# Rescheduling of the normalisation, quantisation front, weight sums and final tile pair in a fused attention and ternary-FFN kernel

A Trainium2 kernel in raw Bass for eight cores, reviewed for correctness before it was run.

## The reference

~~~python
import numpy as np
import jax
import jax.numpy as jnp
def _softmax(x, axis=-1):
    return jax.nn.softmax(x, axis=axis)
def _gelu(x):
    return jax.nn.gelu(x, approximate=True)
def _silu(x):
    return jax.nn.silu(x)
def _sigmoid(x):
    return jax.nn.sigmoid(x)
def _layernorm(x, axis=-1, eps=1e-5):
    m = jnp.mean(x, axis=axis, keepdims=True)
    v = jnp.var(x, axis=axis, keepdims=True)
    return (x - m) / jnp.sqrt(v + eps)
def _scatter_add(tgt, idx, src, axis=0):
    return tgt.at[idx].add(src)
def _segment_sum(src, seg, n):
    return jax.ops.segment_sum(src, seg, n)
kernel_name = 'mk_seq_preln_d1_jaxref_1024_73b811'
def setup_inputs(seed: int = 0):
    np.random.seed(seed)
    _w = jnp.asarray
    def _L0_attn_setup():
        import jax, jax.numpy as jnp
        import numpy as np
        B, S, D = (2, 2048, 1024)
        H, DH = (16, 64)
        WINDOW = 128
        key = jax.random.key(seed)
        k1, k2, k3 = jax.random.split(key, 3)
        x = jax.random.normal(k1, (B, S, D), dtype=jnp.float32)
        w_qkv = jax.random.normal(k2, (D, 3 * D), dtype=jnp.float32) * (1.0 / np.sqrt(D))
        w_out = jax.random.normal(k3, (D, D), dtype=jnp.float32) * (1.0 / np.sqrt(D))
        return {'x': x, 'w_qkv': w_qkv, 'w_out': w_out}
    _L0_attn_in = _L0_attn_setup()
    def _L0_ffn_setup():
        import jax, jax.numpy as jnp
        import numpy as np
        QB = 127.0
        EPS = 1e-05
        def _ste(x, q):
            return x + jax.lax.stop_gradient(q - x)
        def bitlinear(x, W, b):
            w_scale = jnp.clip(jnp.mean(jnp.abs(W)), EPS, None)
            Wq = _ste(W, jnp.clip(jnp.round(W / w_scale), -1.0, 1.0) * w_scale)
            x_scale = jnp.clip(jnp.max(jnp.abs(x), axis=-1, keepdims=True), EPS, None)
            xq = _ste(x, jnp.clip(jnp.round(x * (QB / x_scale)), -QB - 1.0, QB) * (x_scale / QB))
            return jnp.einsum('bnd,hd->bnh', xq, Wq) + b
        key = jax.random.key(seed)
        k0, k1, k2 = jax.random.split(key, 3)
        B, N, D = (8, 4096, 1024)
        H = int(D * 4.0)
        x = jax.random.normal(k0, (B, N, D), dtype=jnp.float32)
        W1 = jax.random.normal(k1, (H, D), dtype=jnp.float32) * 0.02
        b1 = jnp.zeros((H,), dtype=jnp.float32)
        W2 = jax.random.normal(k2, (D, H), dtype=jnp.float32) * 0.02
        b2 = jnp.zeros((D,), dtype=jnp.float32)
        return {'x': x, 'W1': W1, 'b1': b1, 'W2': W2, 'b2': b2}
    _L0_ffn_in = _L0_ffn_setup()
    _d = {
        "L0_attn_x": _L0_attn_in["x"],
        "L0_attn_w_qkv": _L0_attn_in["w_qkv"],
        "L0_attn_w_out": _L0_attn_in["w_out"],
        "L0_ffn_W1": _L0_ffn_in["W1"],
        "L0_ffn_b1": _L0_ffn_in["b1"],
        "L0_ffn_W2": _L0_ffn_in["W2"],
        "L0_ffn_b2": _L0_ffn_in["b2"],
    }
    _x0 = _d["L0_attn_x"]
    _d["L0_attn_x"] = jax.random.normal(jax.random.fold_in(jax.random.key(seed), 1), (16, 2048, 1024), dtype=_x0.dtype)
    del _x0
    return _d
def reference(L0_attn_x, L0_attn_w_qkv, L0_attn_w_out, L0_ffn_W1, L0_ffn_b1, L0_ffn_W2, L0_ffn_b2):
    def _L0_attn_ref(x, w_qkv, w_out):
        import jax, jax.numpy as jnp
        import numpy as np
        B, S, D = (2, 2048, 1024)
        H, DH = (16, 64)
        WINDOW = 128
        b, s, d = x.shape
        qkv = (x @ w_qkv).reshape(b, s, 3, H, DH)
        q, k, v = (qkv[:, :, 0], qkv[:, :, 1], qkv[:, :, 2])
        scale = 1.0 / np.sqrt(DH)
        scores = jnp.einsum('bihd,bjhd->bhij', q, k) * scale
        i = jnp.arange(s)[:, None]
        j = jnp.arange(s)[None, :]
        allowed = (j <= i) & (j > i - WINDOW)
        scores = jnp.where(allowed, scores, -jnp.inf)
        attn = jax.nn.softmax(scores, axis=-1)
        out = jnp.einsum('bhij,bjhd->bihd', attn, v).reshape(b, s, d)
        return out @ w_out
    def _L0_ffn_ref(x, W1, b1, W2, b2):
        import jax, jax.numpy as jnp
        import numpy as np
        QB = 127.0
        EPS = 1e-05
        def _ste(x, q):
            return x + jax.lax.stop_gradient(q - x)
        def bitlinear(x, W, b):
            w_scale = jnp.clip(jnp.mean(jnp.abs(W)), EPS, None)
            Wq = _ste(W, jnp.clip(jnp.round(W / w_scale), -1.0, 1.0) * w_scale)
            x_scale = jnp.clip(jnp.max(jnp.abs(x), axis=-1, keepdims=True), EPS, None)
            xq = _ste(x, jnp.clip(jnp.round(x * (QB / x_scale)), -QB - 1.0, QB) * (x_scale / QB))
            return jnp.einsum('bnd,hd->bnh', xq, Wq) + b
        h = bitlinear(x, W1, b1)
        h = jax.nn.gelu(h, approximate=False)
        return bitlinear(h, W2, b2)
    x = L0_attn_x
    x = x + _L0_attn_ref(_layernorm(x, axis=-1), L0_attn_w_qkv, L0_attn_w_out)
    x = x + _L0_ffn_ref(_layernorm(x, axis=-1), L0_ffn_W1, L0_ffn_b1, L0_ffn_W2, L0_ffn_b2)
    return x
~~~

## The kernel before

This version passed the check below.

Parts that the change does not touch are left out, as marked.

~~~python
import numpy as np
import ml_dtypes
from contextlib import ExitStack
import concourse.bass as bass
import concourse.mybir as mybir
from concourse.bass_utils import run_bass_kernel_spmd
F32 = mybir.dt.float32
BF16 = mybir.dt.bfloat16
F16 = mybir.dt.float16
F8 = mybir.dt.float8e4
AF = mybir.ActivationFunctionType
ALU = mybir.AluOpType
AX = mybir.AxisListType
B, S, D = 16, 2048, 1024
NCORES = 8
SEQ_PC = B // NCORES
T = 128
TPS = S // T
DC = D // 128
HN, DH = 16, 64
HF = 4096
NEG = -1.0e9
RND = 1536.0
RNW = 192.0
BIG = 3.0e38
_SB_BASE = 16640
_SB_TOP = 229376
# ... lines 28 to 33 left out
def _build(nt):
# ... lines 35 to 37 left out
    x_d = nc.dram_tensor("xc", [ntok, D], F32, kind="ExternalInput").ap()
    wqkv_d = nc.dram_tensor("wqkv", [D, 3 * D], F32, kind="ExternalInput").ap()
    wout_d = nc.dram_tensor("wout", [D, D], F32, kind="ExternalInput").ap()
    w1_d = nc.dram_tensor("w1t", [D, HF], F32, kind="ExternalInput").ap()
    w2_d = nc.dram_tensor("w2t", [HF, D], F32, kind="ExternalInput").ap()
    b1_d = nc.dram_tensor("b1", [HF], F32, kind="ExternalInput").ap()
    b2_d = nc.dram_tensor("b2", [D], F32, kind="ExternalInput").ap()
    identb_d = nc.dram_tensor("identb", [128, 128], BF16, kind="ExternalInput").ap()
    masks_d = nc.dram_tensor("masks", [128, 384], F32, kind="ExternalInput").ap()
    y_d = nc.dram_tensor("y", [ntok, D], F32, kind="ExternalOutput").ap()
    x1_d = nc.dram_tensor("x1sp", [ntok, D], F32, kind="Internal").ap()
# ... lines 49 to 91 left out
    PT = [sb("PT%d" % i, D, BF16) for i in range(2)]
# ... lines 93 to 120 left out
    HT = [sb("HT%d" % i, 2 * D, BF16, at=qT_at + i * 4096) for i in range(4)]
    SX = [sb("SX%d" % i, 2 * D, BF16, at=msc_at + i * 4096) for i in range(3)]
    X6 = sb("X6", 16 * 512, F8, at=PT_at)
    X1 = sb("X1", 16 * 512, F8, at=stg_at)
    with ExitStack() as ctx:
        def ps(name, n, dt):
            return ctx.enter_context(nc.psum_tensor(name, [128, n], dt)).ap()
# ... lines 128 to 132 left out
        SEMS = []
        def sem(name):
            s = _Sem(name)
            s.h = ctx.enter_context(nc.semaphore(name))
            SEMS.append(s)
            return s
        ESEM = {"pe": sem("sP"), "dve": sem("sV"), "act": sem("sA"),
# ... lines 140 to 152 left out
        QUEUE = {"pe": [], "dve": [], "act": [], "pool": [], "sp": []}
        def op(q, fn, waits=(), sig=True):
            s = ESEM[q] if sig else None
            QUEUE[q].append(([w for w in waits if w is not None], fn, s, 1))
            if s is None:
                return None
            s.n += 1
            return (s, s.n)
        def dma(q, out, in_, s, waits=()):
            QUEUE[q].append((
                [w for w in waits if w is not None],
                lambda e: e.dma_start(out=out, in_=in_), s, 16))
            s.n += 16
            return (s, s.n)
        def dma_tr(out, in_, s, waits=()):
            o = out.rearrange("p (c k) -> p c k", c=8)
            QUEUE["sp"].append((
                [w for w in waits if w is not None],
                lambda e: e.dma_start_transpose(out=o, in_=in_), s, 16))
            s.n += 16
# ... lines 173 to 177 left out
        def tr(out, in_, ident, waits=(), sig=False):
            return op("pe", lambda e: e.transpose(out=out, in_=in_,
                                                  identity=ident), waits, sig)
        def act(out, in_, func, waits=(), bias=None, scale=None, accum=None):
            kw = {}
            if bias is not None:
# ... lines 184 to 186 left out
            if accum is not None:
                kw["accum_out"] = accum
            return op("act", lambda e: e.activation(out=out, in_=in_, func=func,
                                                    **kw), waits)
        def ts(q, out, in0, s1, s2, op0, op1=None, waits=()):
# ... lines 192 to 219 left out
        def tok(*key):
            return tk.get(key if len(key) > 1 else key[0])
        tfree = [None, None]
        tturn = [0]
        def tbank():
            i = tturn[0]
            tturn[0] = 1 - i
            return i
        k1 = memset("pool", c_eps, 1e-5)
        k1 = memset("pool", c_rnd, RND)
        k1 = memset("pool", c_off, -RND)
        for c in fhc:
            k1 = memset("pool", c[:, 4:5], 1e-5)
        tk["konst"] = k1
        def load_x(t):
            s = t % 5
            tk["x", t] = dma("sp", xr[s], x_d[t * T:(t + 1) * T, :], d_x[s],
                             [tok("spill", t - 5), tok("sq", t - 5)])
        load_x(0)
        dma("sp", identb, identb_d, d_const)
        tk["cb"] = (d_const, d_const.n)
        pieces = []
# ... lines 242 to 252 left out
        def piece_load(i):
            src, dst, key = pieces[i]
            piece_ld[i] = dma("sp", wst[i % 16], src, d_wst[i % 16],
                              [tok("cast", i - 16)])
        def piece_cast(i):
            src, dst, key = pieces[i]
            w = [piece_ld[i]]
            if i >= 24:
                v = ts("pool", dst, wst[i % 16], 1.0, 0.0, ALU.mult, ALU.add, w)
                tk[key + ("v",)] = v
            elif i % 2 == 0:
                v = vcopy(dst, wst[i % 16], w)
                tk[key + ("v",)] = v
            else:
                v = act(dst, wst[i % 16], AF.Copy, w)
                tk[key + ("a",)] = v
            tk["cast", i] = v
        for i in range(8):
            piece_load(i)
            if i == 3:
                load_x(1)
        dma("sp", masks, masks_d, d_const, [tk["cb"]])
        tk["cm"] = (d_const, d_const.n)
        for i in range(8, 16):
            piece_load(i)
        def ln1_stats(t):
            x = xr[t % 5]
            c = lnc[t % 2]
            a = None
            for h in range(2):
                a = op("dve", lambda e, o=c[:, 6 * h:6 * h + 6],
                       i=x[:, h * 512:(h + 1) * 512]: e.bn_stats(out=o, in_=i),
                       [tok("x", t), tok("xln", t - 2), tok("ln", t - 2)])
            tk["mv", t] = op("dve", lambda e: e.bn_aggr(
                out=c[:, 12:14], in_=c[:, 0:12]), [a])
        def ln1_rstd(t):
            c = lnc[t % 2]
            b = act(c[:, 14:15], c[:, 13:14], AF.Ln,
                    [tok("mv", t), tok("konst")], bias=c_eps)
            b = act(c[:, 15:16], c[:, 14:15], AF.Exp, [b], scale=-0.5)
            tk["ln", t] = act(c[:, 16:17], c[:, 12:13], AF.Identity, [b],
                              scale=c[:, 15:16])
        def xln_(t):
            c = lnc[t % 2]
            tk["xln", t] = ts("pool", xln, xr[t % 5], c[:, 15:16], c[:, 16:17],
                              ALU.mult, ALU.subtract,
                              [tok("ln", t), tok("x", t),
                               tok("xlnT", t - 1)])
        def x_pe(t):
            b = tbank()
            for c in range(DC):
                tk["X", t] = tr(tb[b][:, c * 128:(c + 1) * 128],
                                xln[:, c * 128:(c + 1) * 128], identb,
                                [tok("xln", t), tfree[b], tok("cb")]
                                if c == 0 else (), sig=(c == DC - 1))
            tk["xlnT", t] = tfree[b] = act(xlnT[t % 2], tb[b], AF.Copy,
                                           [tok("X", t), tok("V", t - 2, 1)])
        def x_tr(t):
            tk["xlnT", t] = dma_tr(xlnT[t % 2], xln, d_xlnT[t % 2],
                                   [tok("xln", t), tok("V", t - 2, 1)])
        ffree = [None, None]
        def qk_pe(t, g, half):
            p = None
            w = [tok("xlnT", t), ffree[half], tok("w", g, "v"),
                 tok("w", g, "a")]
            for pr in range(4):
                col = g * D + (half * 4 + pr) * 128
# ... lines 320 to 326 left out
        def qk_ev(t, g, half):
            if g == 0:
                dst = qT[t % 2][:, half * 512:(half + 1) * 512]
            else:
                o = (t % 3) * D + half * 512
                dst = kT[:, o:o + 512]
            ffree[half] = act(dst, fb[half], AF.Copy,
                              [tok("QK"[g], t, half),
                               tok("S", 4 * (t - 2) + 3)])
# ... lines 336 to 356 left out
        def v_ev(t, half):
            ffree[half] = act(vh[t % 3][:, half * 512:(half + 1) * 512],
                              fb[half], AF.Copy,
                              [tok("V", t, half), tok("AV", 4 * (t - 2) + 3)])
            tk["vh", t, half] = ffree[half]
# ... lines 362 to 369 left out
        def s_pe(j):
# ... lines 371 to 374 left out
            for pp in range(2):
                pr = 2 * c + pp
                for o in range(2):
                    p = mm(sc[o][:, pp * 256:pp * 256 + n],
                           qT[t % 2][64 * o:64 * o + 64,
                                     pr * 128:(pr + 1) * 128],
                           keys_of(t, pr, 64 * o), True, True, w,
                           sig=(pp == 1 and o == 1))
                    w = ()
            tk["S", j] = p
        def ttr(j):
            t, c = j // 4, j % 4
            first = t % TPS == 0
            n = 128 if first else 256
            if first:
                m = masks[:, 128:256]
            elif t % 3 == 0:
                m = masks[:, 128:384]
            else:
# ... lines 394 to 513 left out
        def ln2_sum(t):
# ... lines 515 to 517 left out
            tk["nmean", t] = ts("dve", nmean[:, t:t + 1],
                                rsum[:, 2 * t:2 * t + 1], -1.0 / D, None,
                                ALU.mult, waits=[a])
        def ln2_sq(t):
            tk["sq", t] = act(junk, xr[t % 5], AF.Square,
                              [tok("R", t, 0), tok("R", t, 1),
                               tok("nmean", t), tok("sq", t - 1)],
                              bias=nmean[:, t:t + 1],
                              accum=ssq[:, t:t + 1])
        def spill(t):
            tk["spill", t] = dma("pool", x1_d[t * T:(t + 1) * T, :], xr[t % 5],
                                 d_sp[t % 5],
                                 [tok("R", t, 0), tok("R", t, 1)])
        def ln2_rstd(t0, t1):
            a = act(rstd2[:, t0:t1], ssq[:, t0:t1], AF.Ln,
                    [tok("sq", t1 - 1), tok("konst")], scale=1.0 / D,
                    bias=c_eps)
            a = act(rstd2[:, t0:t1], rstd2[:, t0:t1], AF.Exp, [a], scale=-0.5)
            for t in range(t0, t1):
                tk["rstd2", t] = a
# ... lines 538 to 555 left out
        for n in range(ntask):
            prior[n] = last_user.get(slot(n))
            last_user[slot(n)] = n
        def task_load(n):
            kind, i = tasks[n]
            k = slot(n)
            task_ld[n] = dma("sp", stg[k], task_src(kind, i), d_stg[k],
                             [tok("task", prior[n]), tok("w", 3, "a"),
                              tok("w", 3, "v")])
        def scale_sum(g):
            tk["wsum", g] = red(wsc[:, 10 + g:11 + g],
                                absc[:, 32 * g:32 * g + 32],
                                ALU.add, [tok("absa", g), tok("absv", g)])
        def scale_pe(g):
            b = tbank()
            p = mm(tbf[b][:, 0:1], ones, wsc[:, 10 + g:11 + g], True, True,
                   [tok("wsum", g), tfree[b], tok("ones")], sig=True)
            o = 5 * g
            a = ts("dve", wsc[:, o:o + 1], tbf[b][:, 0:1], 1.0 / (HF * D), 1e-5,
                   ALU.mult, ALU.max, [p])
            tfree[b] = a
            tk["rws", g] = recip(wsc[:, o + 1:o + 2], wsc[:, o:o + 1], [a])
            a = ts("dve", wsc[:, o + 3:o + 4], wsc[:, o:o + 1],
                   1.0 / 127.0, None, ALU.mult, waits=[a])
            tk["thr", g] = ts("dve", wsc[:, o + 4:o + 5], wsc[:, o + 3:o + 4],
                              -1.0, None, ALU.mult, waits=[a])
        def task_pool(n):
            kind, i = tasks[n]
            g = 0 if kind[1] == "1" else 1
            tk["task", n] = ts("pool", tern[i % 2], stg[slot(n)],
                               wsc[:, 5 * g + 1:5 * g + 2], RNW, ALU.mult,
                               ALU.add, [task_ld[n], tok("rws", g),
                                         tok("ternq", i % 2)])
        def task_run(n):
# ... lines 590 to 592 left out
            if kind[0] == "a":
                a = absc[:, 32 * g + i:32 * g + i + 1]
                if i % 2 == 0:
                    v = red(a, s, ALU.add, [task_ld[n]], absv=True)
                    tk["absv", g] = v
                else:
                    v = act(s, s, AF.Abs, [task_ld[n]], accum=a)
                    tk["absa", g] = v
                tk["task", n] = v
            else:
                if g == 0:
                    o = (i // 4) * HF + (i % 4) * D
                    dst = W1q[:, o:o + D]
                else:
                    dst = W2q[:, i * D:(i + 1) * D]
                w = tern[i % 2]
                v = ts("dve", w, w, RNW + 1.0, RNW - 1.0, ALU.min, ALU.max,
                       [tok("task", n)])
                v = op("dve", lambda e: e.tensor_scalar(
                    out=dst, in0=w, scalar1=-RNW, scalar2=None, op0=ALU.add,
                    saturate=False),
                    [v, tok("w", 3, "a"), tok("w", 3, "v")]
                    + [tok("task", k) for k in range(90, 96) if g == 1])
                tk["ternq", i % 2] = v
                tk["wq", g] = v
        def load_x1(t):
            s = t % 2
            w = ([tok("spill", nt - 5 + t), tok("sq", nt - 5 + t)] if t < 2
                 else [tok("xq", t - 2)])
            tk["x1", t] = dma("sp", x1f[s], x1_d[t * T:(t + 1) * T, :], d_x1[s],
                              [tok("spill", t)] + w)
        def load_xo(t):
            s = t % 2
            w = ([tok("spill", nt - 2 + t), tok("sq", nt - 2 + t)] if t < 2
                 else [tok("y", t - 2, 0), tok("y", t - 2, 1)])
            tk["xo", t] = dma("sp", x1o[s], x1_d[t * T:(t + 1) * T, :],
                              d_x1[2 + s], [tok("spill", t)] + w)
        b1s = [b1q] + [b1b[:, i * D:(i + 1) * D] for i in range(3)]
        def load_bias(i):
            if i == 4:
                tk["b2"] = dma("sp", b2b, b2_d.partition_broadcast(128),
                               d_bias[4], [tok("V", nt - 1, 1)])
                return
            w = [tok("V", nt - 1, 1)]
            if i == 0:
                w = [tok("ternq", 0), tok("ternq", 1)]
            tk["b1", i] = dma("sp", b1s[i],
                              b1_d[i * D:(i + 1) * D].partition_broadcast(128),
                              d_bias[i], w)
        def front_pool(t):
            x = x1f[t % 2]
            tk["xc", t] = ts("pool", x, x, 1.0, nmean[:, t:t + 1], ALU.mult,
                             ALU.add, waits=[tok("x1", t), tok("nmean", t)])
        def add_bias(t):
            x = x1o[t % 2]
            tk["xbias", t] = tt("pool", x, x, b2b, ALU.add,
                                [tok("b2"), tok("xo", t), tok("S5", t // 2)])
        def front_max(t):
            c = fqc[t % 2]
            a = red(c[:, 0:1], x1f[t % 2], ALU.max,
                    [tok("xc", t), tok("hb", t - 2, 7)], absv=True)
            a = ts("dve", c[:, 1:2], c[:, 0:1], rstd2[:, t:t + 1], 1e-5,
                   ALU.mult, ALU.max, [a, tok("rstd2", t)])
            r = recip(c[:, 2:3], c[:, 1:2], [a])
            r = ts("dve", c[:, 3:4], c[:, 2:3], rstd2[:, t:t + 1], 127.0,
                   ALU.mult, ALU.mult, [r])
            tk["sq1", t] = r
            tk["dq", t] = ts("dve", c[:, 4:5], c[:, 1:2], wsc[:, 3:4], None,
                             ALU.mult, waits=[a, tok("thr", 0)])
        def front_q(t):
            c = fqc[t % 2]
            a = ts("dve", xq, x1f[t % 2], c[:, 3:4], RND,
                   ALU.mult, ALU.add,
                   [tok("sq1", t), tok("xqT", t - 1) if t else tok("xlnT", nt - 1)])
            tk["xq", t] = ts("dve", xqb, xq, -RND, None, ALU.add, waits=[a])
        def xt(t):
            w = tok("W1", t - 2, 7) if t >= 2 else tok("V", nt - 2 + t, 1)
            tk["xqT", t] = dma_tr(xqT[t % 2], xqb, d_xt[t % 2],
                                  [tok("xq", t), w])
        ub = [sc[0], sc[1], fb[0], fb[1]]
        ufree = [None] * 4
# ... lines 674 to 685 left out
        def pre_gelu(t, u):
            c = fqc[t % 2]
            b = ubank(t, u)
            tk["hb", t, u] = ufree[b] = stt(
                hb[u % 4], ub[b], c[:, 4:5], b1s[u // 2][:, (u % 2) * 512:(u % 2 + 1) * 512],
                ALU.mult, ALU.add,
                [tok("W1", t, u), tok("dq", t), tok("b1", u // 2),
                 tok("V", nt - 1, 1),
                 tok("gelu", t, u - 4) if u >= 4 else tok("gelu", t - 1, u + 4)])
        def gelu(t, u):
            tk["gelu", t, u] = act(
                hbuf[:, u * 512:(u + 1) * 512], hb[u % 4], AF.Gelu,
                [tok("hb", t, u), tok("V", nt - 1, 1), tok("hmax", t - 1, u // 2),
                 tok("rnd", t - 1, u // 2)])
        def hmax(t, r):
            tk["hmax", t, r] = red(
                fhc[t % 4][:, r:r + 1], hbuf[:, r * 1024:(r + 1) * 1024],
                ALU.max, [tok("gelu", t, 2 * r + 1), tok("out", t - 4, 0),
                          tok("out", t - 4, 1)],
                absv=True)
        def fh(t):
            c = fhc[t % 4]
# ... lines 708 to 710 left out
            tk["fh", t] = ts("dve", c[:, 7:8], c[:, 6:7], 127.0, None,
                             ALU.mult, waits=[r])
            a = ts("dve", c[:, 8:9], c[:, 5:6], wsc[:, 8:9], None, ALU.mult,
                   waits=[a, tok("thr", 1)])
            tk["s2", t] = ts("dve", c[:, 9:10], c[:, 8:9], -1.0, None,
                             ALU.mult, waits=[a])
        def rnd(t, r):
            tk["rnd", t, r] = act(
                hq[t % 2][:, r * 1024:(r + 1) * 1024],
                hbuf[:, r * 1024:(r + 1) * 1024], AF.Identity,
                [tok("fh", t), tok("hqT", t - 2, r), tok("O", nt - 1, 1)],
                bias=c_rnd, scale=fhc[t % 4][:, 7:8])
        def unoff(t, r):
            h = hq[t % 2][:, r * 1024:(r + 1) * 1024]
            tk["hq", t, r] = act(hqb[t % 2][:, r * 1024:(r + 1) * 1024], h,
                                 AF.Identity, [tok("rnd", t, r)], bias=c_off)
        USES = [("M3", "S1", "S6", "S5"), ("M5",), ("M2",),
                ("M4", "S1", "S7", "S2")]
        def tq(t, r):
            q = (t % 2) * 2 + r // 2
# ... lines 731 to 738 left out
        def htok(p, *qs):
            return [tok("hqT", 2 * p + q // 2, 2 * (q % 2) + i)
                    for q in qs for i in range(2)]
        def asum(p, name):
            o, a, b, f, w = {
                "S1": (SX[0], 0, 3, ALU.add, [tok("M1", p - 1)]),
                "S6": (SX[1], 2, 0, ALU.subtract, [tok("M6", p - 1)]),
                "S7": (SX[2], 1, 3, ALU.subtract, [tok("M7", p - 1)]),
                "S2": (HT[2], 2, 3, ALU.add, [tok("S6", p)]),
                "S5": (HT[1], 1, 0, ALU.add, [tok("S7", p)])}[name]
            if p == 0:
                w = w + [tok("EXP", nstep - 1), tok("T", nstep - 1)]
            tk[name, p] = tt("dve", o, HT[a], HT[b], f, w + htok(p, a, b))
        W3 = W2q.rearrange("p (k n) -> p k n", k=32)
        def blk(i, j, c):
            return W3[:, 16 * i + 4 * c:16 * i + 4 * c + 4,
                      512 * j:512 * j + 512]
        def wsum(q, name, c, waits=()):
            def new(x):
                return x[:, c * 2048:(c + 1) * 2048].rearrange(
                    "p (k n) -> p k n", k=4)
            x1 = new(X1)
            o, a, b, f, w = {
                "X1": (x1, blk(0, 0, c), blk(1, 1, c), ALU.add, []),
                "X3": (blk(0, 1, c), blk(0, 1, c), blk(1, 1, c), ALU.subtract,
                       []),
                "X4": (blk(1, 0, c), blk(1, 0, c), blk(0, 0, c), ALU.subtract,
                       []),
                "X6": (new(X6), blk(0, 1, c), x1, ALU.add,
                       [tok("X3", c), tok("X1", c)]),
                "X7": (new(X7), blk(1, 0, c), x1, ALU.add,
                       [tok("X4", c), tok("X1", c)])}[name]
            tk[name, c] = tk[name] = op(
                q, lambda e: e.tensor_tensor(out=o, in0=a, in1=b, op=f,
# ... lines 773 to 775 left out
        MS = ("M4", "M3", "M1", "M2", "M5", "M6", "M7")
        bfree = []
        def prod(p, name):
            a, b, w = {
                "M4": (HT[3], lambda k: W3[:, 16 + k, 0:512],
                       [tok("X4")] + htok(p, 3)),
                "M3": (HT[0], lambda k: W3[:, k, 512:1024],
                       [tok("X3")] + htok(p, 0)),
                "M1": (SX[0], lambda k: X1[:, k * 512:(k + 1) * 512],
                       [tok("X1"), tok("S1", p)]),
                "M2": (HT[2], lambda k: W3[:, k, 0:512], [tok("S2", p)]),
                "M5": (HT[1], lambda k: W3[:, 16 + k, 512:1024],
                       [tok("S5", p)]),
                "M6": (SX[1], lambda k: X6[:, k * 512:(k + 1) * 512],
                       [tok("X6"), tok("S6", p)]),
                "M7": (SX[2], lambda k: X7[:, k * 512:(k + 1) * 512],
                       [tok("X7"), tok("S7", p)])}[name]
            i = (7 * p + MS.index(name)) % 4
            w = w + [bfree[i]]
            v = None
            for k in range(16):
                v = mm(bank[i], a[:, k * 128:(k + 1) * 128], b(k),
                       k == 0, k == 15, w if k == 0 else (), sig=(k == 15))
            tk[name, p] = v
        def xhalf(t, n):
            return x1o[t % 2][:, n * 512:(n + 1) * 512]
        def store(t, n):
            tk["y", t, n] = dma("sp", y_d[t * T:(t + 1) * T,
                                          n * 512:(n + 1) * 512], xhalf(t, n),
                                d_y[(t % 2) * 2 + n], [tok("out", t, n)])
        INTO = {"M4": ((1, 0, 1), (0, 0, 1)), "M3": ((0, 1, 1), (1, 1, 1)),
                "M1": ((0, 0, 1), (1, 1, 1)), "M2": ((1, 0, 1), (1, 1, -1)),
                "M5": ((0, 1, 1), (0, 0, -1)), "M6": ((1, 1, 1),),
                "M7": ((0, 0, 1),)}
        def into(p, name):
            i = (7 * p + MS.index(name)) % 4
            for d, n, sign in INTO[name]:
                t = 2 * p + d
                c = 8 if sign > 0 else 9
                x = xhalf(t, n)
                tk["out", t, n] = bfree[i] = stt(
                    x, bank[i], fhc[t % 4][:, c:c + 1], x, ALU.mult, ALU.add,
                    [tok(name, p), tok("s2", t), tok("xbias", t),
                     tok("out", t, n)])
        ln1_stats(0)
        ln1_rstd(0)
        xln_(0)
# ... lines 823 to 858 left out
        for j in range(7, nstep):
            k = 1
            if j < 43 and j % 3 == 0:
                k = 2
            elif 43 <= j < 80 and j % 6 == 5:
                k = 2
            for _ in range(k):
# ... lines 866 to 873 left out
        def fill(t, c, h):
            last = t + 1 == nt
            if t == 0:
                if c == 0:
                    return (lambda: v_pe(1, h)), (lambda: v_ev(1, h))
                return None, None
            if c == 2 and t >= 1:
                def res():
                    ffree[h] = resid(t - 1, h, fb[h])
                return (lambda: o_pe(t - 1, h, fb[h], ffree[h])), res
            if not last:
                if c < 2:
                    return ((lambda: qk_pe(t + 1, c, h)),
# ... lines 887 to 897 left out
        def loads():
            while to_load and (prior[to_load[0]] is None or
                               tok("task", prior[to_load[0]]) is not None):
                task_load(to_load.pop(0))
        lt = nt - 1
        prev_ev = None
        for j in range(nstep):
# ... lines 905 to 910 left out
            if j == 5:
                tk["ones"] = memset("pool", ones, 1.0,
                                    [tok("w", 3, "a"), tok("w", 3, "v")])
            if j == 5 or (c in (1, 3) and to_load and to_load[0] >= 96):
                loads()
            if nxt:
                s_pe(j + 1)
                ttr(j + 1)
            if prev_ev is not None:
                prev_ev()
            if c == 3 and t >= 1:
# ... lines 922 to 937 left out
            if j == 2:
                x_pe(2)
            if f1 is not None:
                f1()
                if c != 2 and not late:
                    e1()
            for n in mine:
# ... lines 945 to 955 left out
            if c == 0 and t >= 1:
# ... lines 957 to 960 left out
                if j > 5:
                    loads()
            if c == 2 and f1 is not None:
                e1()
            if c == 2:
# ... lines 966 to 974 left out
            if late and c != 2:
                e1()
            if f2 is not None:
                f2()
            prev_ev = e2
# ... lines 980 to 991 left out
                    piece_cast(i)
            if t == nt - 3 and c == 3:
                load_x1(0)
                load_bias(0)
            if t == nt - 3:
                wsum("pool", "X1", c, [tok("task", n) for n in
                                       range(ntask - 2, ntask)])
            if t == nt - 2:
                if c == 0:
                    ln2_rstd(0, nt - 4)
                    front_pool(0)
                if c == 1:
                    load_x1(1)
                    front_max(0)
                if c == 2:
                    front_q(0)
                    front_pool(1)
                if c == 3:
                    xt(0)
                    for i in range(1, 5):
                        load_bias(i)
                wsum("pool", "X3", c)
            if late:
                if c == 1:
                    load_x1(2)
                if c == 2:
                    for u in range(4):
                        gelu(0, u)
                    front_pool(2)
                if c == 3:
                    front_max(1)
                    front_q(1)
                    xt(1)
                    load_x1(3)
                wsum("pool", "X4", c)
        ufree[0] = ufree[1] = tok("TTR", nstep - 1)
        av_pe(nstep - 1)
        for u in (4, 5):
            pre_gelu(0, u)
        norm(lt, 1)
        for u in (6, 7):
            w1_pe(0, u)
            pre_gelu(0, u)
        at_pe(lt)
        hmax(0, 0)
        hmax(0, 1)
        for u in range(4, 8):
            gelu(0, u)
        hmax(0, 2)
        hmax(0, 3)
        fh(0)
        front_max(2)
        front_q(2)
        xt(2)
        for h in range(2):
            o_pe(lt, h, av[:, h * 512:(h + 1) * 512], tok("N", lt, 1))
        def w1_stage(t, pend, mid=None, tail=None):
            if pend:
                for r in range(2):
                    rnd(t - 1, r)
                    unoff(t - 1, r)
            for u in range(8):
                w1_pe(t, u)
                pre_gelu(t, u)
                if not pend or u >= 4:
                    gelu(t, u)
                elif u < 2:
                    gelu(t, u)
                    rnd(t - 1, 2 + u)
                    unoff(t - 1, 2 + u)
                elif u == 3:
                    gelu(t, 2)
                    gelu(t, 3)
                if mid is not None:
                    mid(u)
                if u % 2 == 1 and u >= 3:
                    hmax(t, u // 2 - 1)
            if tail is not None:
                tail()
            hmax(t, 3)
            fh(t)
        def sums(p):
            def mid(u):
                n = {1: "S1", 2: "S6", 3: "S2", 4: "S7", 6: "S5"}.get(u)
                if n is not None:
                    asum(p, n)
            return mid
        def after_first(u):
            if u == 3:
                for h in range(2):
                    resid(lt, h, av[:, h * 512:(h + 1) * 512])
                ln2_sum(lt)
                for t in (lt - 1, lt):
                    ln2_sq(t)
                spill(lt)
        front_pool(3)
        for c in range(4):
            wsum("pool", "X7", c, [tok("V", lt, 1), tok("xq", 2)])
        w1_stage(1, True, after_first)
        for r in range(4):
            tq(0, r)
        load_xo(0)
        front_max(3)
        front_q(3)
        xt(3)
        for c in range(4):
            wsum("pool", "X6", c, [tok("O", lt, 1), tok("AV", nstep - 1),
                                   tok("AT", lt), tok("xq", 3)])
        def first(p):
            add_bias(2 * p)
            add_bias(2 * p + 1)
            prod(p, "M4")
            into(p, "M4")
        np_ = nt // 2
        bfree += [tok("R", lt, 0), tok("R", lt, 1), tfree[0], tfree[1]]
        for p in range(np_):
            a, b = 2 * p + 2, 2 * p + 3
            last = p == np_ - 1
            more = p + 2 < np_
            if more:
                if p >= 1:
                    load_xo(2 * p)
                load_xo(2 * p + 1)
                load_x1(a + 2)
                load_x1(b + 2)
            else:
                load_xo(2 * p)
                load_xo(2 * p + 1)
            if not last:
                if more:
                    front_pool(a + 2)
                    front_pool(b + 2)
                w1_stage(a, p == 0, sums(p) if p else None)
                if p == 0:
                    for r in range(4):
                        tq(1, r)
                w1_stage(b, True, None if p else sums(0), lambda: first(p))
            else:
                for u in range(8):
                    sums(p)(u)
                first(p)
            if p == 1:
                ln2_rstd(nt - 4, nt)
            if not last:
                for r in range(4):
                    rnd(b, r)
                    unoff(b, r)
            if more:
                front_max(a + 2)
                front_q(a + 2)
                xt(a + 2)
            for n in MS[1:]:
                prod(p, n)
                into(p, n)
                if n == "M3" and more:
                    front_max(b + 2)
                    front_q(b + 2)
                if n == "M3" and not last:
                    tq(b, 2)
                    tq(b, 3)
                    tq(a, 0)
                    tq(a, 1)
                    if more:
                        xt(b + 2)
                if n == "M2":
                    if not last:
                        tq(b, 0)
                        tq(b, 1)
                    store(2 * p + 1, 0)
                if n == "M5":
                    if not last:
                        tq(a, 2)
                        tq(a, 3)
                    store(2 * p, 1)
                if n == "M6":
                    store(2 * p + 1, 1)
            store(2 * p, 0)
        QUEUE["sp"].append(([tok("y", t, n) for t in (nt - 2, nt - 1)
                             for n in range(2)], None, None, 0))
        def run(q):
            def body(eng):
                seen = {}
                for waits, fn, s, amt in QUEUE[q]:
                    for ws, val in waits:
                        if val > 0 and seen.get(ws.name, 0) < val:
                            eng.wait_ge(ws.h, val)
                            seen[ws.name] = val
                    if fn is None:
                        continue
                    ins = fn(eng)
                    if s is not None:
                        ins.then_inc(s.h, amt)
            return body
        with nc.Block() as block:
            block.tensor(run("pe"))
            block.vector(run("dve"))
            block.scalar(run("act"))
            block.gpsimd(run("pool"))
            block.sync(run("sp"))
    mybir.codegen_inst_isa_subclasses(nc)
    return nc
# ... lines 1193 to 1200 left out
_NC_CACHE = {}
def kernel(L0_attn_x, L0_attn_w_qkv, L0_attn_w_out, L0_ffn_W1, L0_ffn_b1,
# ... lines 1203 to 1208 left out
    b1 = np.ascontiguousarray(np.asarray(L0_ffn_b1, dtype=np.float32))
    b2 = np.ascontiguousarray(np.asarray(L0_ffn_b2, dtype=np.float32))
    identb, masks = _consts()
    nt = SEQ_PC * TPS
    if nt not in _NC_CACHE:
        _NC_CACHE[nt] = _build(nt)
    nc = _NC_CACHE[nt]
    in_maps = []
    for c in range(NCORES):
        xs = np.ascontiguousarray(
            x[c * SEQ_PC:(c + 1) * SEQ_PC].reshape(SEQ_PC * S, D))
        in_maps.append({
            "xc": xs, "wqkv": wqkv, "wout": wout, "w1t": w1t, "w2t": w2t,
            "b1": b1, "b2": b2, "identb": identb,
            "masks": masks,
        })
# ... lines 1225 to 1228 left out
~~~

## The change

The change shortens stalls around the attention-to-FFN transition and at the tail. LN1 now produces a negated mean term so that `xln_` is a multiply-add. The front of tiles 1 and 3 moves earlier, and the Pool weight sums are held behind the DVE quantisation steps. The last two tiles reload their residual into the free `x1f` buffers, so the last pair's loads, bias adds and Strassen-style operand sums can run during the pair before it.

~~~diff
--- before.py
+++ after.py
@@ -288,15 +288,16 @@
         def ln1_rstd(t):
             c = lnc[t % 2]
             b = act(c[:, 14:15], c[:, 13:14], AF.Ln,
                     [tok("mv", t), tok("konst")], bias=c_eps)
+            n = act(c[:, 17:18], c[:, 12:13], AF.Copy, scale=-1.0)
             b = act(c[:, 15:16], c[:, 14:15], AF.Exp, [b], scale=-0.5)
-            tk["ln", t] = act(c[:, 16:17], c[:, 12:13], AF.Identity, [b],
+            tk["ln", t] = act(c[:, 16:17], c[:, 17:18], AF.Identity, [n, b],
                               scale=c[:, 15:16])
         def xln_(t):
             c = lnc[t % 2]
             tk["xln", t] = ts("pool", xln, xr[t % 5], c[:, 15:16], c[:, 16:17],
-                              ALU.mult, ALU.subtract,
+                              ALU.mult, ALU.add,
                               [tok("ln", t), tok("x", t),
                                tok("xlnT", t - 1)])
         def x_pe(t):
             b = tbank()
@@ -620,13 +621,17 @@
             w = ([tok("spill", nt - 5 + t), tok("sq", nt - 5 + t)] if t < 2
                  else [tok("xq", t - 2)])
             tk["x1", t] = dma("sp", x1f[s], x1_d[t * T:(t + 1) * T, :], d_x1[s],
                               [tok("spill", t)] + w)
+        def xo(t):
+            return x1f[t % 2] if t >= nt - 2 else x1o[t % 2]
         def load_xo(t):
             s = t % 2
             w = ([tok("spill", nt - 2 + t), tok("sq", nt - 2 + t)] if t < 2
                  else [tok("y", t - 2, 0), tok("y", t - 2, 1)])
-            tk["xo", t] = dma("sp", x1o[s], x1_d[t * T:(t + 1) * T, :],
+            if t >= nt - 2:
+                w = [tok("xq", t)]
+            tk["xo", t] = dma("sp", xo(t), x1_d[t * T:(t + 1) * T, :],
                               d_x1[2 + s], [tok("spill", t)] + w)
         b1s = [b1q] + [b1b[:, i * D:(i + 1) * D] for i in range(3)]
         def load_bias(i):
             if i == 4:
@@ -643,11 +648,12 @@
             x = x1f[t % 2]
             tk["xc", t] = ts("pool", x, x, 1.0, nmean[:, t:t + 1], ALU.mult,
                              ALU.add, waits=[tok("x1", t), tok("nmean", t)])
         def add_bias(t):
-            x = x1o[t % 2]
+            x = xo(t)
             tk["xbias", t] = tt("pool", x, x, b2b, ALU.add,
-                                [tok("b2"), tok("xo", t), tok("S5", t // 2)])
+                                [tok("b2"), tok("xo", t), tok("S5", t // 2)
+                                 if t < nt - 2 else None])
         def front_max(t):
             c = fqc[t % 2]
             a = red(c[:, 0:1], x1f[t % 2], ALU.max,
                     [tok("xc", t), tok("hb", t - 2, 7)], absv=True)
@@ -797,9 +803,9 @@
                 v = mm(bank[i], a[:, k * 128:(k + 1) * 128], b(k),
                        k == 0, k == 15, w if k == 0 else (), sig=(k == 15))
             tk[name, p] = v
         def xhalf(t, n):
-            return x1o[t % 2][:, n * 512:(n + 1) * 512]
+            return xo(t)[:, n * 512:(n + 1) * 512]
         def store(t, n):
             tk["y", t, n] = dma("sp", y_d[t * T:(t + 1) * T,
                                           n * 512:(n + 1) * 512], xhalf(t, n),
                                 d_y[(t % 2) * 2 + n], [tok("out", t, n)])
@@ -1009,22 +1015,22 @@
                 if c == 3:
                     xt(0)
                     for i in range(1, 5):
                         load_bias(i)
-                wsum("pool", "X3", c)
+                wsum("pool", "X3", c, [tok("xq", 0)])
             if late:
+                if c == 0:
+                    front_max(1)
                 if c == 1:
                     load_x1(2)
+                    front_q(1)
+                    xt(1)
+                    load_x1(3)
                 if c == 2:
                     for u in range(4):
                         gelu(0, u)
                     front_pool(2)
-                if c == 3:
-                    front_max(1)
-                    front_q(1)
-                    xt(1)
-                    load_x1(3)
-                wsum("pool", "X4", c)
+                wsum("pool", "X4", c, [tok("xq", 1)])
         ufree[0] = ufree[1] = tok("TTR", nstep - 1)
         av_pe(nstep - 1)
         for u in (4, 5):
             pre_gelu(0, u)
@@ -1071,29 +1077,31 @@
             hmax(t, 3)
             fh(t)
         def sums(p):
             def mid(u):
-                n = {1: "S1", 2: "S6", 3: "S2", 4: "S7", 6: "S5"}.get(u)
+                n = {1: "S1", 2: "S6", 3: "S2", 4: "S7", 5 if p == 0 else 6:
+                     "S5"}.get(u)
                 if n is not None:
                     asum(p, n)
             return mid
         def after_first(u):
+            if u == 2:
+                front_max(3)
+                front_q(3)
             if u == 3:
                 for h in range(2):
                     resid(lt, h, av[:, h * 512:(h + 1) * 512])
                 ln2_sum(lt)
                 for t in (lt - 1, lt):
                     ln2_sq(t)
                 spill(lt)
         front_pool(3)
+        w1_stage(1, True, after_first)
         for c in range(4):
-            wsum("pool", "X7", c, [tok("V", lt, 1), tok("xq", 2)])
-        w1_stage(1, True, after_first)
+            wsum("pool", "X7", c, [tok("V", lt, 1), tok("xq", 3)])
         for r in range(4):
             tq(0, r)
         load_xo(0)
-        front_max(3)
-        front_q(3)
         xt(3)
         for c in range(4):
             wsum("pool", "X6", c, [tok("O", lt, 1), tok("AV", nstep - 1),
                                    tok("AT", lt), tok("xq", 3)])
@@ -1113,11 +1121,14 @@
                     load_xo(2 * p)
                 load_xo(2 * p + 1)
                 load_x1(a + 2)
                 load_x1(b + 2)
-            else:
+            elif not last:
                 load_xo(2 * p)
                 load_xo(2 * p + 1)
+            if p == np_ - 2:
+                load_xo(nt - 2)
+                load_xo(nt - 1)
             if not last:
                 if more:
                     front_pool(a + 2)
                     front_pool(b + 2)
@@ -1126,11 +1137,10 @@
                     for r in range(4):
                         tq(1, r)
                 w1_stage(b, True, None if p else sums(0), lambda: first(p))
             else:
-                for u in range(8):
-                    sums(p)(u)
-                first(p)
+                prod(p, "M4")
+                into(p, "M4")
             if p == 1:
                 ln2_rstd(nt - 4, nt)
             if not last:
                 for r in range(4):
@@ -1162,11 +1172,20 @@
                     if not last:
                         tq(a, 2)
                         tq(a, 3)
                     store(2 * p, 1)
+                    if p == np_ - 2:
+                        add_bias(nt - 2)
+                        add_bias(nt - 1)
+                        asum(p + 1, "S1")
+                        asum(p + 1, "S6")
+                        asum(p + 1, "S2")
                 if n == "M6":
                     store(2 * p + 1, 1)
             store(2 * p, 0)
+            if p == np_ - 2:
+                asum(p + 1, "S7")
+                asum(p + 1, "S5")
         QUEUE["sp"].append(([tok("y", t, n) for t in (nt - 2, nt - 1)
                              for n in range(2)], None, None, 0))
         def run(q):
             def body(eng):
~~~

## The check

The check is the build for the chip, then a run in the instruction-level simulator with its race detector on. The run must end, and the outputs must be finite and agree with the reference within bounds. The ways it can end:

A. it passes
B. a data race: two accesses to the same memory (SBUF, PSUM or DRAM) that nothing orders, a PSUM bank conflict among them
C. a semaphore race: a wait that different increments can meet, or an increment or clear that is not ordered with a wait and can change what the wait sees
D. deadlock or hang: instructions wait on each other for ever, whether the build finds the cycle, the simulator stops, or the run times out
E. NaN or inf turns up in an output or on the way
F. wrong values: finite, but they differ from the reference by more than the check allows
G. a read of memory that was never written or still holds another tile's data, or an access out of bounds
H. the build refuses the kernel: no space, an operand or instruction that the hardware rules do not allow, or a check of the builder such as low-precision accumulation
I. the chip stops the program with an error

## The review, before the run

`nt` is 32 and `np_` is 16. Every wait names an operation emitted earlier, and queues keep emission order, so a wait cycle cannot form. The danger is the reverse: `tok()` returns None for something not yet emitted, and the wait silently disappears.

**LN1.** The new Copy has no wait of its own, but it follows the Ln on ACT, which waited on `mv`. The Identity waits on `[n, b]`. The signs agree: -mean·rstd is now added. Column 17 needs `lnc` to be at least 18 wide. That declaration is not shown, so a small doubt remains.

**Fronts of tiles 0 and 1, X3, X4, X7.**
- `front_max(1)` finds `xc` of tile 1 already emitted.
- `load_x1(3)` follows `front_q(1)`.
- `xt(1)` has its V token.
- X7 moves later and still precedes M7.

These are safe.

**Front of tile 3.** `front_max(3)` now runs at u == 2 of `w1_stage(1, ...)`. It writes `fqc[3 % 2]`, which is also tile 1's buffer. Its guard `tok("hb", t - 2, 7)` is `hb(1,7)`, not yet emitted, so it is None. `pre_gelu(1, 3..7)` then reads `c[:, 4:5]` holding tile 3's dequantisation scale. DVE waits inside `front_max` and `front_q` order these accesses, so this gives wrong values rather than a race. The scale is off by perhaps 10 to 15 percent on 5/8 of the hidden units, for one tile in 32.

**Residual loads at p = 14.** The SP queue receives `load_xo(28)`, `load_xo(29)`, `load_xo(30)`, `load_xo(31)` back to back.
- The buffers are disjoint: 28 and 29 use `x1o`, 30 and 31 use `x1f`. The `xq` wait closes the reuse of `x1f`.
- The semaphore is still `d_x1[2 + s]`, so 28 and 30 share `d_x1[2]`, and 29 and 31 share `d_x1[3]`.
- The old `load_xo(30)` waited on `y(28, *)`, which follows the use of `xo(28)`. The new wait is `[tok("xq", t)]`, and `xq(30)` was produced during p = 13. Nothing makes load 30 wait for load 28 to land.
- Loads of even tiles 0 to 28 are fifteen, so `xo(28)` is value 240 and `xo(30)` is 256. `add_bias(28)` waits for 240. Eight increments from each transfer would meet it with half of tile 28 missing.
- Pool has little to do before that wait, so it can already be blocked there while both transfers fly.

The Trainium skill's DMA page describes this hazard: sixteen engines count up independently, and two in-flight DMAs need separate semaphores. Elsewhere the kernel avoids it. `masks` waits on `tok("cb")`, apparently only because it shares `d_const` with `identb` on the same queue.

**Stores.** `store(28, n)` and `store(30, n)` on `d_y` are no longer ordered either. The only remaining wait on them is for the full total, so it is unambiguous.

**Early sums.** At M5 of p = 14 the code emits `asum(p + 1, "S6")`, which writes `SX[1]`. Its guard is `tok("M6", 14)`, but `prod(14, "M6")` comes one trip later in `MS`, so the guard is None. PE then reads `SX[1]` for M6 of pair 14 while DVE may be writing pair 15's sum into it. Nothing orders the two, so this is a true data race.
- S1 is safe, because M1(14) is already emitted.
- S2 is safe, because it waits on S6 and its transposes.
- S7 and S5 are safe, because they come after M7.
- Moving S5 to u = 5 for p = 0 still follows S7.

**PSUM.** Banks and `bfree` rotation are unchanged.

**Order of discovery.** The wrong scale shows only in the final comparison. The `d_x1` ambiguity occurs at the start of p = 14, before two whole W1 stages. The `SX[1]` race follows at M5/M6 of that pair. The place that deserves the least trust is the early `load_xo(nt - 2)` / `load_xo(nt - 1)` on shared semaphores, with early S6 close behind. If the detector treats same-queue DMAs as ordered, the data race comes first.

Chances: A 2%, B 37%, C 49%, D 1%, E 1%, F 6%, G 1%, H 2%, I 1%.

Forecast: C.

## The result

The version failed with a semaphore race.

~~~text
SemaphoreRace: Pool (I-20244) waits for semaphore $147 dL2 >= 240, which can be met by SP (I-21347) (incremented it to 240) and also by SP (I-21351) (incremented it to 256): on hardware the wait may pass after either.
~~~

## The repair

A later version passed the same check. Against the failing version:

~~~diff
--- before.py
+++ after.py
@@ -625,19 +625,20 @@
         def xo(t):
             return x1f[t % 2] if t >= nt - 2 else x1o[t % 2]
         def load_xo(t):
             s = t % 2
             w = ([tok("spill", nt - 2 + t), tok("sq", nt - 2 + t)] if t < 2
                  else [tok("y", t - 2, 0), tok("y", t - 2, 1)])
             if t >= nt - 2:
                 w = [tok("xq", t)]
             tk["xo", t] = dma("sp", xo(t), x1_d[t * T:(t + 1) * T, :],
-                              d_x1[2 + s], [tok("spill", t)] + w)
+                              d_x1[s if t >= nt - 2 else 2 + s],
+                              [tok("spill", t)] + w)
         b1s = [b1q] + [b1b[:, i * D:(i + 1) * D] for i in range(3)]
         def load_bias(i):
             if i == 4:
                 tk["b2"] = dma("sp", b2b, b2_d.partition_broadcast(128),
                                d_bias[4], [tok("V", nt - 1, 1)])
                 return
             w = [tok("V", nt - 1, 1)]
             if i == 0:
                 w = [tok("ternq", 0), tok("ternq", 1)]
@@ -1171,22 +1172,23 @@
                 if n == "M5":
                     if not last:
                         tq(a, 2)
                         tq(a, 3)
                     store(2 * p, 1)
                     if p == np_ - 2:
                         add_bias(nt - 2)
                         add_bias(nt - 1)
                         asum(p + 1, "S1")
+                if n == "M6":
+                    store(2 * p + 1, 1)
+                    if p == np_ - 2:
                         asum(p + 1, "S6")
                         asum(p + 1, "S2")
-                if n == "M6":
-                    store(2 * p + 1, 1)
             store(2 * p, 0)
             if p == np_ - 2:
                 asum(p + 1, "S7")
                 asum(p + 1, "S5")
         QUEUE["sp"].append(([tok("y", t, n) for t in (nt - 2, nt - 1)
                              for n in range(2)], None, None, 0))
         def run(q):
             def body(eng):
                 seen = {}
~~~

## Which parts matter

Each of these was run through the same check:

- only the part of the repair at lines 634 to 634 (from `d_x1[2 + s], [tok("spill", t)] + w)`) of the failing version: failed with a data race ("RaceCondition: Single-core race (core 0) / WRITE(SX1_130) without proper synchronization with prior op READ(SX1_130) which is PE instruction #11347, but this WRITE is only synchronized with PE instructions through #11346. / Prior Instruction I-12483 :  PE Matmult out=[dt.float32@tB_set:[[512, 128], [1, 512]]] in=[dt.float8e4@X6_132_set:[[8192, 128], [1, 512]], dt.bfloat16@SX1_130_set:[[2048, 128], [1, 128]]] start_tensor_calc=True stop_tensor_calc=False tile_size=(128, 128) tile_position=(0, 0) ")
- only the part of the repair at lines 1180 to 1183 (from `asum(p + 1, "S6")`) of the failing version: failed with a semaphore race, as before

## Why

The fault is that loads of two tiles now share one semaphore while both can be in flight. `nt` is 32 and `np_` is 16, so the new block `if p == np_ - 2:` runs at p = 14. There the SP queue receives `load_xo(28)`, `load_xo(29)`, `load_xo(30)` and `load_xo(31)` in a row. All four signal `d_x1[2 + s]`, so 28 and 30 share one semaphore and 29 and 31 share another.

The counts match the message. Each load adds 16. The even tiles 0 to 28 are fifteen loads, so tile 28 carries the token 240, and tile 30 raises the value to 256. `add_bias(28)` on Pool waits on `tok("xo", t)`, which is the wait for dL2 >= 240. The two SP instructions are the loads of tiles 28 and 30.

Before the change, the load of tile 30 waited on `tok("y", t - 2, 0)` and its twin. The stores of tile 28 follow `out`, which follows `xbias`, which had already waited for 240. The change replaced that list with `w = [tok("xq", t)]`. `xq(30)` comes from `front_q(a + 2)` at p = 13 and says nothing about whether load 28 has landed. The new wait protects the buffer `x1f`, but the old one had also kept the semaphore's increments apart.

The first part of the repair, `d_x1[s if t >= nt - 2 else 2 + s]`, moves the last two loads to the semaphores of `load_x1`, which serve the same `x1f` buffers. This is a cure. The even x1 loads 0 to 30 are sixteen, so x1(30) is 256 and the reload of tile 30 is 272. The reload waits on `xq(30)`, which follows `front_max(30)`, then `xc(30)`, whose Pool operation waited for 256. No waiter for 256 is left when the reload begins. The odd pair is alike, with token 240 for tile 29 on the old semaphore; the tool printed only one pair.

The second part removes a separate data race. `asum(p + 1, "S6")` stood under `n == "M5"`, and its guard `tok("M6", p - 1)` names M6 of pair 14. `MS` places M6 one trip later, so the token was still None and the wait vanished. DVE could write `SX[1]` while M6 of pair 14 was reading it. Moving S6 under `n == "M6"`, after `prod` and `into`, makes the token exist. S2 moves with it because S2 overwrites `HT[2]`, which S6 reads, and waits on `tok("S6", p)`.

The part runs decide that there are two independent faults. With only the semaphore line, the check reports the data race: a write of SX1_130 against a PE matmul that also reads X6_132, the M6 operands. With only the moved sums, the semaphore race stays. The semaphore line alone therefore removes the reported message, and both parts are needed to pass.

The repair leaves the LN1 sign change, the Pool waits on `xq`, the earlier fronts, the S5 step and the S1 call untouched. They have no part in either report.

One fault remains by the code shown. `front_max(3)` at `u == 2` still rewrites `fqc[1]`, from which the code shown has `pre_gelu(1, 3)` to `pre_gelu(1, 7)` read `c[:, 4:5]`. The later version passes with this unchanged, so it does not break the check's bounds. By these lines five of tile 1's eight units take tile 3's scale; the size of that error was not measured.

## On a chip

Yes, it could do harm: the sixteen DMA engines count up independently, so from 224 eight engines finishing both loads can reach 240 while tile 28 is half landed, and if that still holds when `add_bias` has also passed its wait for S5 of pair 14, it uses stale bytes that the late data overwrites. The Trainium skill's page "DMA: Bandwidth & Descriptors" reports stale partitions measured on trn2 from two in-flight DMAs sharing a semaphore; this kernel's case on a chip is not run.

## The review in hindsight

The review chose the right letter for the right cause. The deciding step was to compare the old and new wait lists of `load_xo` and ask what besides the buffer the old one had ordered: "Nothing makes load 30 wait for load 28 to land." It then counted fifteen loads to 240 and put tile 30 at 256, the very numbers in the message.

It also found the second fault, the None guard of the early S6. It ranked the two by trip order: the shared semaphore at the start of p = 14, the `SX[1]` write at M5/M6 of that pair. The run with only the semaphore line confirms that the data race was waiting behind.

One statement was not borne out: "The wrong scale shows only in the final comparison." The wrong scale itself follows from the lines shown, but the later version passes with it in place, so the comparison did not catch it. The review gave the size of the scale error and its share of units and tiles, but no estimate against the check's bounds; its 6% for F kept this from misleading the forecast.

## What to carry to other kernels

When a DMA's wait list is replaced, check two things the old wait may have done: protect the buffer, and keep two loads on one semaphore from being in flight together. For a load moved to another buffer, check which semaphore it signals, and, unless the only wait left on it is for the full total, that the earlier loads on that semaphore have landed before it starts. When work is hoisted in code whose token lookup returns None for operations not yet emitted, confirm that each guard's operation comes earlier in emission order, because otherwise the wait silently disappears.
